# A change to a kernel

A Trainium2 kernel in Tile for eight cores. Each change is traced through the code before it is run; then its result is given, and at the end why.

## The inputs

From the reference program:

~~~python
kernel_name = 'mk_flamingo_gated_d1_seqx_r4_59e8da'
~~~

The reference program's inputs, by name, type and shape, before any split over the cores:

~~~text
x: bfloat16 [4, 512, 512]
fside_BxS2xS2_0: bfloat16 [4, 512, 512]
ctx_1024: bfloat16 [4, 512, 256]
g_xattn: bfloat16 [1]
g_ffn: bfloat16 [1]
L0_ffn_gate_w: bfloat16 [16, 512]
L0_ffn_w_gate: bfloat16 [16, 512, 352]
L0_ffn_w_up: bfloat16 [16, 512, 352]
L0_ffn_w_down: bfloat16 [16, 352, 512]
L0_ffn_ws_gate: bfloat16 [512, 704]
L0_ffn_ws_up: bfloat16 [512, 704]
L0_ffn_ws_down: bfloat16 [704, 512]
~~~

## The kernel

This version passes the check below.

~~~python
import concourse.bass as bass
from concourse import mybir
from concourse.libnrt import ArmIdentity, get_dma_mask_from_physical
F32 = mybir.dt.float32
BF = mybir.dt.bfloat16
F16 = mybir.dt.float16
I32 = mybir.dt.int32
U32 = mybir.dt.uint32
ALU = mybir.AluOpType
AF = mybir.ActivationFunctionType
AX = mybir.AxisListType
E = mybir.EngineType
GROUPS = [list(range(8))]
CORES = ("core_a", "core_b", "hbm")
PAIRS = ("core_a", "core_b")
EPS = 1e-6
LN_EPS = 1e-5
MAGIC = 1536.0
BIG = 2048.0
ROWS = 2304
MCH = [(0, 128), (128, 128), (256, 96)]
SCH = [(0, 128), (128, 128), (256, 128), (384, 128), (512, 128), (640, 64)]
def input_shard_spec():
    return {
        "x": (PAIRS, "hbm", None),
        "fside_BxS2xS2_0": (PAIRS, None, None),
        "ctx_1024": (PAIRS, None, None),
        "L0_ffn_w_gate": (CORES, None, None),
        "L0_ffn_w_up": (CORES, None, None),
        "L0_ffn_w_down": (CORES, None, None),
    }
def kernel(tc, ins, outs):
    nc = tc.nc
    V, S, G, T = nc.vector, nc.scalar, nc.gpsimd, nc.tensor
    x_in, w_in, dw_in = ins["x"], ins["fside_BxS2xS2_0"], ins["ctx_1024"]
    out = outs[0]
    phys = {ArmIdentity(k, n=128).logical: k for k in range(128)}
    def after(ins_, *events):
        for e in events:
            tc.add_manual_dep(
                ins_.ins, e.ins.name,
                mybir.DependencyInfo(mybir.DependencyClass.Sync, mybir.DependencyReason.DATA),
                reason="load order",
            )
        return ins_
    with (
        tc.sbuf_pool(name="const", bufs=1) as cp,
        tc.sbuf_pool(name="wts", bufs=1) as wp,
        tc.sbuf_pool(name="work", bufs=1) as sp,
        tc.sbuf_pool(name="rot", bufs=2) as rp,
        tc.psum_pool(name="ps", bufs=7) as pp,
        tc.psum_pool(name="fin", bufs=1) as fp,
        tc.manual_schedule(engines={E.PE, E.Activation, E.DVE, E.Pool, E.SP}),
    ):
        def st(shape, dt=F32, name=None, pool=None, **k):
            return (pool or sp).tile(shape, dt, name=name, **k)
        def ps(shape, dt=F32):
            return pp.tile(shape, dt, name="ps", tag="ps")
        def fl(t):
            return t[:].rearrange("p a b -> p (a b)")
        pid = nc.partition_id()
        x_sb = st([128, 2, 512], BF, "x_sb", wp)
        for j in range(2):
            nc.sync.dma_start(out=x_sb[:, j], in_=x_in[0, j * 128:(j + 1) * 128])
        w_sb = st([128, 4, 512], BF, "w_sb", wp)
        for c in range(2):
            nc.sync.dma_start(out=w_sb[:, 2 * c:2 * c + 2], in_=w_in[0, 256 * c:256 * c + 256].rearrange("(c p) d -> p c d", p=128))
        dw_sb = st([128, 4, 256], BF, "dw_sb", wp)
        gw_sb = st([16, 512], BF, "gw_sb", wp)
        nc.sync.dma_start(out=gw_sb[:], in_=ins["L0_ffn_gate_w"][:, :])
        gx_sb = st([128, 2], BF, "gx_sb", wp)
        nc.sync.dma_start(out=gx_sb[:, 0:1], in_=ins["g_xattn"][:].rearrange("(o k) -> o k", o=1).broadcast_to([128, 1]))
        nc.sync.dma_start(out=gx_sb[:, 1:2], in_=ins["g_ffn"][:].rearrange("(o k) -> o k", o=1).broadcast_to([128, 1]))
        par = pid % 2
        spp = nc.sync.partition_id()
        for o in range(2):
            at = ((spp + o) % 2) * 128
            nc.sync.dma_start(out=dw_sb[:, :, o * 128:o * 128 + 128], in_=dw_in[0].rearrange("(c p) i -> p c i", p=128)[:, :, bass.ds(at, 128)])
        xg = nc.dram_tensor("xg", [2560, 528], BF)
        yp = nc.dram_tensor("yp", [ROWS, 512], BF)
        e255d = nc.dram_tensor("e255d", [16, 512], BF)
        amx_all = st([128, 8, 8], F32, "amx_all")
        ama_all = st([128, 8, 3], F32, "ama_all")
        wq = st([128, 2, 514], F32, "wq")
        m_all = st([128, 8, 32], F16, "m_all")
        parts = [st([128, 8, 256], BF, f"parts{q}") for q in range(4)]
        fin_all = [st([128, 8, 256], BF, f"fin_all{q}") for q in range(4)]
        zero = st([128, 1056], BF, "zero", cp)
        V.memset(zero[:, 0:512], 0.0)
        lneps = st([128, 1], F32, "lneps", cp)
        V.memset(lneps[:], LN_EPS)
        warm = st([128, 1], F32, "warm", cp)
        def table(f):
            S.activation(warm[:], lneps[:], f)
        table(AF.Sqrt)
        iota_i = st([128, 128], I32, "iota_i", cp)
        G.iota(iota_i[:], pattern=[[1, 128]], base=0, channel_multiplier=0)
        col_i = st([128, 1], I32, "col_i", cp)
        G.iota(col_i[:], pattern=[[0, 1]], base=0, channel_multiplier=1)
        iota_f = st([128, 128], F32, "iota_f", cp)
        V.tensor_copy(iota_f[:], iota_i[:])
        col = st([128, 1], F32, "col", cp)
        V.tensor_copy(col[:], col_i[:])
        id32 = st([128, 128], F32, "id32", cp)
        V.tensor_scalar(out=id32[:], in0=iota_f[:], scalar1=col[:], scalar2=None, op0=ALU.is_equal)
        idb = st([128, 128], BF, "idb", cp)
        V.tensor_copy(idb[:], id32[:])
        id16 = st([128, 128], F16, "id16", cp)
        S.copy(id16[:], id32[:])
        hot = fp.tile([128, 512], F32, name="hot")
        def heat(n, cols=512):
            for _ in range(n):
                T.matmul(hot[:, 0:cols], zero[:, 0:128], zero[:, 0:cols], start=True, stop=True)
        heat(6)
        cc_ctx = tc.collective(
            replica_groups=GROUPS, sems=15,
            shared_outs=[amx_all[:], ama_all[:], wq[:], xg[:, :], m_all[:], e255d[:, :]]
            + [t[:] for t in parts] + [t[:] for t in fin_all],
        )
        with cc_ctx as cc:
            sems = cc.sems
            def send(i, dst, src, **kind):
                return cc.remote_dma_broadcast_einops(dst, src, remote_sem=sems[i], **kind)
            def bcast(i, dst, src, **kind):
                inc = send(i, dst, src, **kind)
                return cc.wait_inc(sems[i], inc, acquire=[dst])
            def stats(src, j, mv):
                b6 = rp.tile([128, 6], F32, name="b6")
                V.bn_stats(out=b6[:], in_=src)
                V.bn_aggr(out=mv[:, j], in_=b6[:])
            def rowbc(colt, n, b=None, lo=0):
                b = b or ps([128, n, 128])
                for c in range(n):
                    T.transpose(b[:, lo + c], colt[:, lo + c:lo + c + 1].broadcast_to([128, 128]), id32[:])
                return b
            utri = st([128, 128], F16, "utri", cp)
            G.tensor_scalar(out=utri[:], in0=iota_f[:], scalar1=col[:], scalar2=None, op0=ALU.is_gt)
            ones = st([128, 128], F16, "ones", cp)
            G.memset(ones[:], 1.0)
            nbig = st([128, 128], F16, "nbig", cp)
            G.tensor_scalar(out=nbig[:], in0=id32[:], scalar1=-BIG, scalar2=None, op0=ALU.mult)
            ut32 = st([32, 32], F16, "ut32", cp)
            G.tensor_copy(ut32[:], utri[0:32, 0:32])
            G.memset(ut32[0:16, 16:32], 0.0)
            vi = st([128, 16], I32, "vi", cp)
            G.iota(vi[:].rearrange("p (r j) -> p r j", j=2), pattern=[[128, 8], [1280, 2]], base=-1024, channel_multiplier=1)
            vc = st([128, 16], F32, "vc", cp)
            G.tensor_copy(vc[:], vi[:])
            di = st([128, 2], I32, "di", cp)
            G.iota(di[:], pattern=[[128, 2]], base=0, channel_multiplier=1)
            dump = st([128, 2], F32, "dump", cp)
            G.tensor_copy(dump[:], di[:])
            prevm = st([128, 64], F16, "prevm", cp)
            G.memset(prevm[:], 0.0)
            for r in range(1, 8):
                G.memset(prevm[:, r * 8:r * 8 + r], 1.0)
            iotaL = st([128, 128, 16], F16, "iotaL", cp)
            def iota_part(i):
                G.tensor_scalar(out=iotaL[:, 32 * i:32 * i + 32], in0=iota_i[:, 32 * i:32 * i + 32].unsqueeze(2).broadcast_to([128, 32, 16]), scalar1=-BIG, scalar2=None, op0=ALU.add)
            iota_part(0)
            iota_part(1)
            mv = st([128, 2, 2], F32, "mv")
            sd = st([128, 2], F32, "sd")
            rs = st([128, 2], F32, "rs")
            xn = st([128, 2, 512], F32, "xn")
            ax = st([128, 2, 512], F32, "ax")
            aw = st([128, 4, 512], BF, "aw")
            amx = st([128, 2, 4], F32, "amx")
            for j in range(2):
                stats(x_sb[:, j], j, mv)
                S.activation(sd[:, j:j + 1], mv[:, j, 1:2], AF.Sqrt, bias=lneps[:])
            pT = []
            for j in range(2):
                V.reciprocal(rs[:, j:j + 1], sd[:, j:j + 1])
                V.tensor_scalar(out=xn[:, j], in0=x_sb[:, j], scalar1=mv[:, j, 0:1], scalar2=rs[:, j:j + 1], op0=ALU.subtract, op1=ALU.mult)
                p = ps([128, 4, 128])
                for c in range(4):
                    T.transpose(p[:, c], xn[:, j, c * 128:(c + 1) * 128], id32[:])
                pT.append(p)
            heat(4)
            for c in range(2):
                S.activation(aw[:, 2 * c:2 * c + 2], w_sb[:, 2 * c:2 * c + 2], AF.Abs)
            ta = st([128, 2, 512], BF, "ta")
            V.tensor_tensor(out=ta[:, 0], in0=aw[:, 0], in1=aw[:, 1], op=ALU.max)
            V.tensor_reduce(out=amx[:, 0], in_=pT[0][:], axis=AX.X, op=ALU.max, apply_absolute_value=True)
            V.tensor_reduce(out=amx[:, 1], in_=pT[1][:], axis=AX.X, op=ALU.max, apply_absolute_value=True)
            got1 = bcast(0, amx_all[:], fl(amx), repeat="R p f -> S p R f")
            G.memset(zero[:, 512:1056], 0.0)
            iota_part(2)
            for j in range(2):
                S.activation(ax[:, j], xn[:, j], AF.Abs)
            t1w = st([128, 512], BF, "t1w")
            V.tensor_tensor(out=ta[:, 1], in0=aw[:, 2], in1=aw[:, 3], op=ALU.max)
            V.tensor_tensor(out=t1w[:], in0=ta[:, 0], in1=ta[:, 1], op=ALU.max)
            def colmax_t(t, n):
                p = ps([128, n, 128], BF)
                for c in range(n):
                    T.transpose(p[:, c], t[:, c * 128:(c + 1) * 128], idb[:])
                return p
            def colmax(p, n, name):
                m = st([128, n], F32, name + "m")
                V.tensor_reduce(out=m[:], in_=p[:], axis=AX.X, op=ALU.max, apply_absolute_value=True)
                m1 = st([128, n], F32, name + "m1")
                V.tensor_scalar(out=m1[:], in0=m[:], scalar1=EPS, scalar2=None, op0=ALU.max)
                r = st([128, n], F32, name + "r")
                V.reciprocal(r[:], m1[:])
                return r
            gwc = st([16, 512], F32, "gwc", cp)
            gsum = st([16, 1], F32, "gsum", cp)
            gmean = st([16, 1], F32, "gmean", cp)
            gwT = st([128, 4, 16], F32, "gwT", cp)
            cp_ = colmax_t(t1w, 4)
            gjunk = st([16, 512], BF, "gjunk", cp)
            S.activation(gjunk[:], gw_sb[:], AF.Copy, accum_out=gsum[:])
            wr = colmax(cp_, 4, "cw")
            dwT = st([128, 2, 512], BF, "dwT")
            dp = ps([128, 2, 512], BF)
            for o in range(2):
                for c in range(4):
                    T.transpose(dp[:, o, c * 128:(c + 1) * 128], dw_sb[:, c, o * 128:(o + 1) * 128], idb[:])
            S.copy(dwT[:], dp[:])
            heat(6)
            cdm = st([128, 2], F32, "cdm")
            def cd_max(o):
                V.tensor_reduce(out=cdm[:, o:o + 1], in_=dwT[:, o], axis=AX.X, op=ALU.max, apply_absolute_value=True)
            wsg = st([128, 4, 704], BF, "wsg", wp)
            nc.sync.dma_start(out=wsg[:], in_=ins["L0_ffn_ws_gate"].rearrange("(c p) i -> p c i", p=128))
            wsu = st([128, 4, 704], BF, "wsu", wp)
            after(nc.sync.dma_start(out=wsu[:], in_=ins["L0_ffn_ws_up"].rearrange("(c p) i -> p c i", p=128)), got1)
            wg, wu, wd = [], [], []
            def load_expert(k, got=None):
                a = st([128, 4, 352], BF, f"wg{k}", wp)
                ld = nc.sync.dma_start(out=a[:], in_=ins["L0_ffn_w_gate"][k].rearrange("(c p) i -> p c i", p=128))
                if got is not None:
                    after(ld, got)
                b = st([128, 4, 352], BF, f"wu{k}", wp)
                nc.sync.dma_start(out=b[:], in_=ins["L0_ffn_w_up"][k].rearrange("(c p) i -> p c i", p=128))
                c = st([128, 3, 512], BF, f"wd{k}", wp)
                nc.sync.dma_start(out=c[:, 0:2], in_=ins["L0_ffn_w_down"][k, 0:256].rearrange("(c p) h -> p c h", p=128))
                nc.sync.dma_start(out=c[0:96, 2], in_=ins["L0_ffn_w_down"][k, 256:352])
                wg.append(a); wu.append(b); wd.append(c)
            load_expert(0)
            nc.sync.dma_start(out=xg[1024:1280].rearrange("(p j) d -> p (j d)", j=2), in_=zero[:])
            def smooth(mx, n, wr, name):
                pm = st([128, n], F32, name + "pm")
                V.tensor_reduce(out=pm[:], in_=mx, axis=AX.XY, op=ALU.max)
                q = st([128, n], F32, name + "q")
                V.scalar_tensor_tensor(out=q[:], in0=pm[:], scalar=EPS, in1=wr[:], op0=ALU.max, op1=ALU.mult)
                s = st([128, n], F32, name + "s")
                S.activation(s[:], q[:], AF.Sqrt)
                s2 = st([128, n], F32, name + "s2")
                V.tensor_scalar(out=s2[:], in0=s[:], scalar1=EPS, scalar2=None, op0=ALU.max)
                r = st([128, n], F32, name + "r")
                V.reciprocal(r[:], s2[:])
                return s2, r
            s1, r1 = smooth(amx_all[:, bass.ds((pid // 2) * 2, 2)].rearrange("p r (j c) -> p c r j", c=4), 4, wr, "sm1")
            cd_max(0)
            sb = rowbc(s1, 4)
            sb2 = rowbc(s1, 4)
            rb = rowbc(r1, 4)
            heat(6)
            sbS = st([128, 512], F32, "sbS")
            rbS = st([128, 512], F32, "rbS")
            def scales(rm, sc, inv):
                V.tensor_scalar(out=sc, in0=rm, scalar1=EPS, scalar2=1.0 / 127.0, op0=ALU.max, op1=ALU.mult)
                V.reciprocal(inv, sc)
            def rowmax(mag, row, acc, n):
                junk = rp.tile([128, n], BF, name=f"junk{n}")
                V.tensor_tensor_reduce(out=junk[:], in0=mag, in1=row, scale=1.0, scalar=0.0, op0=ALU.mult, op1=ALU.max, accum_out=acc)
            def quant(src, inv, nk, eng=None):
                q = rp.tile([128, nk * 128], F16, name=f"q{nk}{eng is V}")
                if eng is V:
                    V.tensor_scalar(out=q[:], in0=src, scalar1=inv, scalar2=MAGIC, op0=ALU.mult, op1=ALU.add)
                else:
                    S.activation(q[:], src, AF.Copy, scale=inv, bias=MAGIC)
                p = ps([128, nk, 128], F16)
                for k in range(nk):
                    T.transpose(p[:, k], q[:, k * 128:(k + 1) * 128], id16[:])
                return p
            def evac(eng, dst, p):
                if eng is S:
                    S.activation(dst, p[:], AF.Copy, bias=-MAGIC)
                else:
                    V.tensor_scalar(out=dst, in0=p[:], scalar1=-MAGIC, scalar2=None, op0=ALU.add)
            ws = st([128, 2, 512], F32, "ws")
            xs = st([128, 2, 512], F32, "xs")
            wm = st([128, 2], F32, "wm")
            xm = st([128, 2], F32, "xm")
            winv = st([128, 2], F32, "winv")
            xsc = st([128, 2], F32, "xsc")
            xinv = st([128, 2], F32, "xinv")
            xqT = st([128, 4, 256], BF, "xqT")
            scales_of = lambda o: wq[:, o, 512:514]
            ints_of = lambda o: wq[:, o, 0:512].bitcast(BF).rearrange("p (k e) -> p k e", k=4)
            wsc = scales_of(0)
            w1_ = lambda t, c: t[:, c:c + 1]
            wqs = lambda i: ints_of(0)[:, :, i * 128:(i + 1) * 128]
            xq = lambda j: xqT[:, :, j * 128:(j + 1) * 128]
            def mine(t, i):
                return t[:, bass.ds(par + 2 * i, 1)].rearrange("p o d -> p (o d)")
            def w_max(i):
                rowmax(mine(aw, i), fl(sb), w1_(wm, i), 512)
            def x_max(j):
                rowmax(ax[:, j], fl(rb), w1_(xm, j), 512)
            def sc_(rm, sc):
                V.tensor_scalar(out=sc, in0=rm, scalar1=EPS, scalar2=1.0 / 127.0, op0=ALU.max, op1=ALU.mult)
            S.copy(sbS[:], fl(sb2))
            S.copy(rbS[:], fl(rb))
            G.tensor_tensor(out=ws[:, 1], in0=mine(w_sb, 1), in1=sbS[:], op=ALU.mult)
            G.tensor_tensor(out=xs[:, 0], in0=xn[:, 0], in1=rbS[:], op=ALU.mult)
            w_max(0)
            V.tensor_tensor(out=ws[:, 0], in0=mine(w_sb, 0), in1=fl(sb), op=ALU.mult)
            sc_(w1_(wm, 0), w1_(wsc, 0))
            w_max(1)
            V.reciprocal(w1_(winv, 0), w1_(wsc, 0))
            sc_(w1_(wm, 1), w1_(wsc, 1))
            x_max(0)
            V.reciprocal(w1_(winv, 1), w1_(wsc, 1))
            x_max(1)
            V.tensor_tensor(out=xs[:, 1], in0=xn[:, 1], in1=rbS[:], op=ALU.mult)
            sc_(xm[:], xsc[:])
            p0 = quant(ws[:, 0], w1_(winv, 0), 4)
            heat(1)
            p1 = quant(ws[:, 1], w1_(winv, 1), 4)
            heat(2)
            evac(S, wqs(0), p0)
            V.reciprocal(xinv[:], xsc[:])
            evac(S, wqs(1), p1)
            for arm in tc.SwitchCoreId([E.Pool], n=128):
                me = arm.logical % 8
                to = ArmIdentity(phys[arm.logical - me + (me ^ 1)], n=128).pa
                mask = get_dma_mask_from_physical(arm.pa.phys, to.phys)
                back = get_dma_mask_from_physical(to.phys, arm.pa.phys)
                cc.remote_dma(wq[:, 1], wq[:, 0], remote_sem=sems[4], pid=to.pnc, routing_id=to.rid, dma_engine_mask=mask)
                gotp = cc.wait_inc(sems[4], bin(back).count("1"), acquire=[wq[:, 1]])
            xscb_p = rowbc(xsc, 2)
            xscb = st([128, 256], F32, "xscb")
            px1 = quant(xs[:, 1], w1_(xinv, 1), 4, V)
            heat(1)
            px0 = quant(xs[:, 0], w1_(xinv, 0), 4)
            heat(1)
            S.copy(xscb[:], fl(xscb_p))
            table(AF.Silu)
            tg = st([128, 2], F32, "tg", cp)
            S.activation(tg[:], gx_sb[:], AF.Tanh)
            evac(V, xq(1), px1)
            evac(V, xq(0), px0)
            cd_max(1)
            cdm1 = st([128, 2], F32, "cdm1")
            V.tensor_scalar(out=cdm1[:], in0=cdm[:], scalar1=EPS, scalar2=None, op0=ALU.max)
            dr = st([128, 2], F32, "dr")
            V.reciprocal(dr[:], cdm1[:])
            iota_part(3)
            G.tensor_scalar(out=gmean[:], in0=gsum[:], scalar1=1.0 / 512.0, scalar2=None, op0=ALU.mult)
            G.tensor_scalar(out=gwc[:], in0=gw_sb[:], scalar1=gmean[:], scalar2=None, op0=ALU.subtract)
            aT = st([128, 2, 256], F32, "aT")
            ama = st([128, 3], F32, "ama")
            hs = st([128, 2, 2, 256], F32, "hs")
            sg = st([128, 2, 256], F32, "sg")
            hp = {}
            for o in range(2):
                for i in range(2):
                    hp[o, i] = ps([128, 256])
                    for k in range(4):
                        T.matmul(hp[o, i][:], ints_of(o)[:, k, i * 128:(i + 1) * 128], xqT[:, k], start=(k == 0), stop=(k == 3))
            def hid(o, i):
                V.scalar_tensor_tensor(out=hs[:, o, i], in0=hp[o, i][:], scalar=w1_(scales_of(o), i), in1=xscb[:], op0=ALU.mult, op1=ALU.mult)
                if i == 0:
                    S.activation(sg[:, o], hs[:, o, 0], AF.Silu)
            def unit(o):
                V.tensor_tensor(out=aT[:, o], in0=sg[:, o], in1=hs[:, o, 1], op=ALU.mult)
            def unit_max(o):
                V.tensor_reduce(out=ama[:, o:o + 1], in_=aT[:, o], axis=AX.X, op=ALU.max, apply_absolute_value=True)
            hid(0, 0)
            hid(0, 1)
            unit(0)
            hid(1, 0)
            unit_max(0)
            S.copy(ama[:, 2:3], ama[:, 0:1])
            hid(1, 1)
            unit(1)
            unit_max(1)
            pg = ps([128, 4, 16])
            for c in range(4):
                T.transpose(pg[:, c], gwc[:, c * 128:(c + 1) * 128], id32[0:16, 0:16])
            got2 = bcast(1, ama_all[:], ama[:], repeat="R p f -> S p R f")
            xT = xs[:].rearrange("p j (c q) -> p j c q", c=4)
            pxT = []
            for j in range(2):
                p = ps([128, 4, 128], BF)
                for c in range(4):
                    T.transpose(p[:, c], x_sb[:, j, c * 128:(c + 1) * 128], idb[:])
                pxT.append(p)
            S.copy(xT[:, 0], pxT[0][:])
            table(AF.Sqrt)
            S.copy(gwT[:], pg[:])
            S.copy(xT[:, 1], pxT[1][:])
            lgx_p = ps([128, 2, 16])
            def logits_x(j):
                for c in range(4):
                    T.matmul(lgx_p[:, j], xT[:, j, c], gwT[:, c], start=(c == 0), stop=(c == 3))
            heat(9)
            logits_x(0)
            heat(3)
            fl2 = st([128, 2], F32, "fl2")
            V.scalar_tensor_tensor(out=fl2[:], in0=ama[:, 0:2], scalar=EPS, in1=dr[:], op0=ALU.max, op1=ALU.mult)
            V.tensor_scalar(out=fl2[:], in0=fl2[:], scalar1=EPS * EPS, scalar2=None, op0=ALU.max)
            load_expert(1, gotp)
            wsd = st([128, 6, 512], BF, "wsd", wp)
            after(nc.sync.dma_start(out=wsd[:, 0:5], in_=ins["L0_ffn_ws_down"][0:640].rearrange("(c p) h -> p c h", p=128)), got2)
            nc.sync.dma_start(out=wsd[0:64, 5], in_=ins["L0_ffn_ws_down"][640:704])
            yz = yp[:, :].rearrange("(q p j) d -> p q (j d)", p=128, j=2)
            def zero_rows(q0, q1):
                return nc.sync.dma_start(out=yz[:, q0:q1], in_=zero[:, 0:1024].unsqueeze(1).broadcast_to([128, q1 - q0, 1024]))
            zero_rows(0, 5)
            pair = (pid // 2) * 2 + (pid + 1) % 2
            q3 = st([128, 2], F32, "q3")
            for c in range(2):
                V.tensor_scalar(out=q3[:, c:c + 1], in0=ama_all[:, bass.ds(pair, 1), 1 + c], scalar1=dr[:, c:c + 1], scalar2=fl2[:, c:c + 1], op0=ALU.mult, op1=ALU.max)
            s3 = st([128, 2], F32, "s3")
            S.activation(s3[:], q3[:], AF.Sqrt)
            r3 = st([128, 2], F32, "r3")
            V.reciprocal(r3[:], s3[:])
            asT = st([128, 2, 256], F32, "asT")
            dm = st([128, 4], F32, "dm")
            am = st([128, 2], F32, "am")
            dsc = st([128, 4], F32, "dsc")
            dinv = st([128, 4], F32, "dinv")
            asc = st([128, 2], F32, "asc")
            ainv = st([128, 2], F32, "ainv")
            dst = st([128, 4], F32, "dst")
            dqT = st([128, 2, 512], BF, "dqT")
            aqT = st([128, 2, 256], BF, "aqT")
            def ds_mul(eng, o, half):
                cs = slice(256 * half, 256 * half + 256)
                if eng is S:
                    S.activation(ws[:, o, cs], dwT[:, o, cs], AF.Copy, scale=s3[:, o:o + 1])
                else:
                    V.tensor_scalar(out=ws[:, o, cs], in0=dwT[:, o, cs], scalar1=s3[:, o:o + 1], scalar2=None, op0=ALU.mult)
            def rows(src, b):
                p = ps([128, 2, 256])
                for c in range(2):
                    for o in range(2):
                        T.transpose(p[:, c, o * 128:(o + 1) * 128], src[:, o, 256 * b + c * 128:256 * b + c * 128 + 128], id32[:])
                return p
            qd = st([128, 4, 256], F16, "qd")
            q32 = ws[:].rearrange("p a (b c) -> p (a b) c", b=2)
            def quant_pair(p, inv, dst_, engs, ev, at=None):
                q = [rp.tile([128, 256], F16, name=f"qd{engs[c] is V}")[:] if at is None else qd[:, at + c] for c in range(2)]
                t = ps([128, 2, 256], F16)
                for c in range(2):
                    if engs[c] is V:
                        V.tensor_scalar(out=q[c], in0=p[:, c], scalar1=w1_(inv, c), scalar2=MAGIC, op0=ALU.mult, op1=ALU.add)
                    else:
                        S.activation(q[c], p[:, c], AF.Copy, scale=w1_(inv, c), bias=MAGIC)
                    for k in range(2):
                        T.transpose(t[:, k, c * 128:(c + 1) * 128], q[c][:, k * 128:(k + 1) * 128], id16[:])
                    heat(1, 256)
                return t
            def ints32(eng, c):
                eng.tensor_scalar(out=q32[:, c], in0=qd[:, c], scalar1=-MAGIC, scalar2=None, op0=ALU.add)
            def row_max(p, m):
                V.tensor_reduce(out=m, in_=p[:], axis=AX.X, op=ALU.max, apply_absolute_value=True)
            ds_mul(S, 0, 0)
            ds_mul(V, 1, 0)
            for o in range(2):
                V.tensor_scalar(out=asT[:, o], in0=aT[:, o], scalar1=r3[:, o:o + 1], scalar2=None, op0=ALU.mult)
            ds_mul(S, 0, 1)
            ds_mul(S, 1, 1)
            pd0 = rows(ws, 0)
            pa0 = rows(asT, 0)
            pd1 = rows(ws, 1)
            logits_x(1)
            lgx = st([128, 2, 16], F32, "lgx")
            S.copy(lgx[:], lgx_p[:])
            row_max(pd0, dm[:, 0:2])
            row_max(pa0, am[:])
            sc_(dm[:, 0:2], dsc[:, 0:2])
            sc_(am[:], asc[:])
            V.reciprocal(dinv[:, 0:2], dsc[:, 0:2])
            V.reciprocal(ainv[:], asc[:])
            row_max(pd1, dm[:, 2:4])
            te0 = quant_pair(pd0, dinv[:, 0:2], dqT[:, :, 0:256], (S, S), V, 0)
            ints32(G, 0)
            ints32(G, 1)
            te1 = quant_pair(pa0, ainv, aqT[:], (S, V), V)
            sc_(dm[:, 2:4], dsc[:, 2:4])
            evac(V, dqT[:, :, 0:256], te0)
            V.reciprocal(dinv[:, 2:4], dsc[:, 2:4])
            V.tensor_scalar(out=dst[:], in0=dsc[:], scalar1=tg[:, 0:1], scalar2=None, op0=ALU.mult)
            dscb_p = rowbc(dst, 4)
            dscb = st([128, 512], F32, "dscb")
            gs_ = st([128, 4, 16], F32, "gs_")
            V.tensor_tensor(out=gs_[:], in0=gwT[:], in1=dst[:].unsqueeze(2).broadcast_to([128, 4, 16]), op=ALU.mult)
            te2 = quant_pair(pd1, dinv[:, 2:4], dqT[:, :, 256:512], (S, S), V, 2)
            ints32(G, 2)
            evac(V, aqT[:], te1)
            ints32(V, 3)
            evac(V, dqT[:, :, 256:512], te2)
            aq32 = asT
            S.copy(dscb[:], fl(dscb_p))
            evac(S, aq32[:], te1)
            gp = ps([128, 2, 16])
            for c in range(4):
                for k in range(2):
                    T.matmul(gp[:, k], q32[:, c, k * 128:(k + 1) * 128], gs_[:, c], start=(c == 0 and k == 0), stop=(c == 3 and k == 1))
            gq = st([128, 2, 16], F32, "gq")
            V.tensor_copy(gq[:], gp[:])
            x1 = st([128, 2, 512], F32, "x1")
            m8 = st([128, 2, 8], F32, "m8")
            i8 = st([128, 2, 8], U32, "i8")
            mv2 = st([128, 2, 2], F32, "mv2")
            sd2 = st([128, 2], F32, "sd2")
            rs2 = st([128, 2], F32, "rs2")
            nb = st([128, 2], F32, "nb")
            nrs = st([128, 2], F32, "nrs")
            xb = st([128, 2, 512], BF, "xb")
            t1 = st([128, 2, 512], F32, "t1")
            yp_ = []
            lg2 = None
            for j in range(2):
                y = ps([128, 512])
                for k in range(2):
                    T.matmul(y[:], aqT[:, k, j * 128:(j + 1) * 128], dqT[:, k], start=(k == 0), stop=(k == 1))
                yp_.append(y)
            lg2 = ps([128, 2, 16])
            for j in range(2):
                for k in range(2):
                    T.matmul(lg2[:, j], aq32[:, k, j * 128:(j + 1) * 128], gq[:, k], start=(k == 0), stop=(k == 1))
            hiT = st([128, 4, 256], BF, "hiT")
            o12 = st([128, 2, 2, 16], F32, "o12")
            own = st([128, 2, 16], F16, "own")
            lg = st([128, 2, 16], F32, "lg")
            b6 = st([128, 6], F32, "b6x")
            S.activation(t1[:, 1], yp_[1][:], AF.Copy, scale=asc[:, 1:2])
            G.tensor_tensor(out=t1[:, 1], in0=t1[:, 1], in1=dscb[:], op=ALU.mult)
            V.scalar_tensor_tensor(out=t1[:, 0], in0=yp_[0][:], scalar=asc[:, 0:1], in1=dscb[:], op0=ALU.mult, op1=ALU.mult)
            for j in range(2):
                V.scalar_tensor_tensor(out=lg[:, j], in0=lg2[:, j], scalar=asc[:, j:j + 1], in1=lgx[:, j], op0=ALU.mult, op1=ALU.add)
            V.tensor_tensor(out=x1[:, 0], in0=t1[:, 0], in1=x_sb[:, 0], op=ALU.add)
            for j in range(2):
                V.max(out=m8[:, j], in_=lg[:, j])
            V.bn_stats(out=b6[:], in_=x1[:, 0])
            for j in range(2):
                V.max_index(out=i8[:, j], in_max=m8[:, j], in_values=lg[:, j])
            V.bn_aggr(out=mv2[:, 0], in_=b6[:])
            for e in range(2):
                V.tensor_tensor(out=o12[:, e], in0=iota_f[:, 0:16].unsqueeze(1).broadcast_to([128, 2, 16]), in1=i8[:, :, e:e + 1].broadcast_to([128, 2, 16]), op=ALU.is_equal)
            V.tensor_tensor(out=own[:], in0=o12[:, 0], in1=o12[:, 1], op=ALU.add)
            bcast(2, m_all[:], fl(own), repeat="R p f -> S p R f")
            G.tensor_tensor(out=x1[:, 1], in0=t1[:, 1], in1=x_sb[:, 1], op=ALU.add)
            heat(6)
            z = st([128, 2], F32, "z")
            e2 = st([128, 2, 2], F32, "e2")
            def gather_x(j):
                return send(3, xg[1280 * j:1280 * j + 1024, 0:512].rearrange("(r p) d -> r p d", r=8), xb[:, j], repeat="R p f -> S R p f", local_sem=sems[14])
            S.activation(sd2[:, 0:1], mv2[:, 0, 1:2], AF.Sqrt, bias=lneps[:])
            V.reciprocal(rs2[:, 0:1], sd2[:, 0:1])
            V.tensor_scalar(out=xb[:, 0], in0=x1[:, 0], scalar1=mv2[:, 0, 0:1], scalar2=rs2[:, 0:1], op0=ALU.subtract, op1=ALU.mult)
            inc = gather_x(0)
            stats(x1[:, 1], 1, mv2)
            S.activation(sd2[:, 1:2], mv2[:, 1, 1:2], AF.Sqrt, bias=lneps[:])
            V.reciprocal(rs2[:, 1:2], sd2[:, 1:2])
            table(AF.Exp)
            V.tensor_scalar(out=xb[:, 1], in0=x1[:, 1], scalar1=mv2[:, 1, 0:1], scalar2=rs2[:, 1:2], op0=ALU.subtract, op1=ALU.mult)
            V.tensor_scalar(out=nrs[:], in0=rs2[:], scalar1=-1.0, scalar2=None, op0=ALU.mult)
            inc += gather_x(1)
            V.tensor_tensor(out=nb[:], in0=m8[:, :, 0], in1=nrs[:], op=ALU.mult)
            for j in range(2):
                p = ps([128, 4, 128], BF)
                for c in range(4):
                    T.transpose(p[:, c], xb[:, j, c * 128:(c + 1) * 128], idb[:])
                V.tensor_copy(hiT[:, :, j * 128:(j + 1) * 128], p[:])
                heat(2)
            for j in range(2):
                ex = rp.tile([128, 16], F32, name="ex")
                S.activation(ex[:], lg[:, j], AF.Exp, bias=nb[:, j:j + 1], scale=rs2[:, j:j + 1], accum_out=z[:, j:j + 1])
                S.activation(e2[:, j], m8[:, j, 0:2], AF.Exp, bias=nb[:, j:j + 1], scale=rs2[:, j:j + 1])
            table(AF.Silu)
            rz = st([128, 2], F32, "rz")
            V.reciprocal(rz[:], z[:])
            ew = st([128, 2, 2], F32, "ew")
            w12 = st([128, 2, 2, 16], F32, "w12")
            wown = st([128, 2, 16], F16, "wown")
            V.tensor_tensor(out=ew[:], in0=e2[:], in1=rz[:].unsqueeze(2).broadcast_to([128, 2, 2]), op=ALU.mult)
            for e in range(2):
                V.tensor_tensor(out=w12[:, e], in0=o12[:, e], in1=ew[:, :, e:e + 1].broadcast_to([128, 2, 16]), op=ALU.mult)
            V.tensor_tensor(out=wown[:], in0=w12[:, 0], in1=w12[:, 1], op=ALU.add)
            inc += send(3, xg[:, 512:528].rearrange("(j q) d -> j q d", j=2)[:, 0:1024].rearrange("j (r p) d -> r p j d", r=8), wown[:].bitcast(BF), repeat="R p j f -> S R p j f")
            aS = st([128, 6, 256], BF, "aS")
            def up_mm(wt, xT, o, n):
                p = ps([128, 256])
                for k in range(4):
                    T.matmul(p[0:n], wt[:, k, o:o + n], xT[:, k], start=(k == 0), stop=(k == 3))
                return p
            def up_act(dst, pgt, put, n):
                gs = rp.tile([128, 256], F32, name="gs")
                S.activation(gs[0:n], pgt[0:n], AF.Silu)
                V.tensor_tensor(out=dst, in0=gs[0:n], in1=put[0:n], op=ALU.mult)
            def up_piece(wt_g, wt_u, xT, dst, o, n):
                up_act(dst, up_mm(wt_g, xT, o, n), up_mm(wt_u, xT, o, n), n)
            def shared(m):
                o, n = SCH[m]
                up_piece(wsg, wsu, hiT, aS[0:n, m], o, n)
            Mk = st([128, 2, 16], F16, "Mk")
            V.tensor_copy(Mk[:].rearrange("p k (r j) -> p k r j", j=2),
                          m_all[:].rearrange("p r (j e) -> p r j e", j=2)[:, :, :, bass.ds(pid * 2, 2)].rearrange("p r j k -> p k r j"))
            Mkf = fl(Mk)
            pcnt = ps([32, 1])
            T.matmul(pcnt[:], Mkf, ones[:, 0:1], start=True, stop=True)
            cnt = st([32, 1], F16, "cnt")
            V.tensor_copy(cnt[:], pcnt[:])
            pos = ps([128, 2, 16])
            T.matmul(fl(pos), utri[:], Mkf, start=True, stop=False)
            T.matmul(fl(pos), nbig[:], Mkf, start=False, stop=False)
            T.matmul(fl(pos), cnt[:].broadcast_to([32, 128]), ut32[:], start=False, stop=True)
            sg0 = up_mm(wsg, hiT, 0, 128)
            su0 = up_mm(wsu, hiT, 0, 128)
            heat(1)
            ge = st([128, 2, 16], F32, "ge")
            V.tensor_scalar(out=ge[:], in0=pos[:], scalar1=128.0 - BIG, scalar2=None, op0=ALU.is_ge)
            lo = st([128, 2, 16], F16, "lo")
            V.scalar_tensor_tensor(out=lo[:], in0=ge[:], scalar=-128.0, in1=pos[:], op0=ALU.mult, op1=ALU.add)
            R = st([128, 2, 16, 2], F16, "R")
            G.tensor_tensor(out=R[:, :, :, 1], in0=vc[:].unsqueeze(1).broadcast_to([128, 2, 16]), in1=ge[:], op=ALU.mult)
            G.tensor_tensor(out=R[:, :, :, 0], in0=vc[:].unsqueeze(1).broadcast_to([128, 2, 16]), in1=R[:, :, :, 1], op=ALU.subtract)
            L = st([128, 2, 128, 16], F16, "L")
            idx = st([128, 2, 2], U32, "idx")
            row = st([128, 2, 2], U32, "row")
            spare = st([128, 2, 2], F32, "spare")
            xe = st([128, 2, 2, 528], BF, "xe")
            cc.wait_inc(sems[3], inc, acquire=[xg[:, :]])
            pi = [ps([128, 32, 2]) for k in range(2)]
            def slots(k, i):
                V.tensor_tensor(out=L[:, k, :, i:i + 8], in0=iotaL[:, :, i:i + 8], in1=lo[:, k, i:i + 8].unsqueeze(1).broadcast_to([128, 128, 8]), op=ALU.is_equal)
            last_gather = [None]
            def gather(k):
                for i in range(16):
                    T.matmul(pi[k][:], L[:, k, :, i], R[:, k, i].unsqueeze(1).broadcast_to([128, 32, 2]), start=(i == 0), stop=(i == 15))
                V.tensor_scalar(out=idx[:, k], in0=pi[k][:, 0], scalar1=1024.0, scalar2=None, op0=ALU.add)
                for hh in range(2):
                    last_gather[0] = G.indirect_dma_start(out=xe[:, k, hh], out_offset=None, in_=xg[:, :],
                                         in_offset=bass.IndirectOffsetOnAxis(ap=idx[:, k, hh:hh + 1], axis=0))
            slots(0, 0)
            slots(0, 8)
            slots(1, 0)
            gather(0)
            slots(1, 8)
            up_act(aS[:, 0], sg0, su0, 128)
            sg1 = up_mm(wsg, hiT, 128, 128)
            gather(1)
            after(zero_rows(5, 9), last_gather[0])
            up_act(aS[:, 1], sg1, up_mm(wsu, hiT, 128, 128), 128)
            shared(2)
            xeT = st([128, 2, 4, 256], BF, "xeT")
            aE = st([128, 2, 3, 256], BF, "aE")
            eo = st([128, 2, 2, 512], BF, "eo")
            e255 = st([128, 2, 512], BF, "e255")
            wsl = st([128, 2, 2], F32, "wsl")
            def turn(k, hh, eng):
                p = ps([128, 4, 128], BF)
                for c in range(4):
                    T.transpose(p[:, c], xe[:, k, hh, c * 128:(c + 1) * 128], idb[:])
                if eng is S:
                    S.copy(xeT[:, k, :, hh * 128:(hh + 1) * 128], p[:])
                else:
                    V.tensor_copy(xeT[:, k, :, hh * 128:(hh + 1) * 128], p[:])
            def slot_w(k):
                V.tensor_copy(wsl[:, k], xe[:, k, :, bass.ds(pid * 2 + 512 + k, 1)].bitcast(F16))
            def gate_up(k, m):
                o, n = MCH[m]
                up_piece(wg[k], wu[k], xeT[:, k], aE[0:n, k, m], o, n)
            def down_e(k, hh):
                p = ps([128, 512])
                for m, (o, n) in enumerate(MCH):
                    T.matmul(p[:], aE[0:n, k, m, hh * 128:(hh + 1) * 128], wd[k][0:n, m], start=(m == 0), stop=(m == 2))
                if hh:
                    S.activation(eo[:, k, 1], p[:], AF.Copy, scale=wsl[:, k, 1:2])
                else:
                    V.tensor_scalar(out=eo[:, k, 0], in0=p[:], scalar1=wsl[:, k, 0:1], scalar2=None, op0=ALU.mult)
                return p
            def scatter(k):
                prev = None
                for hh in (1, 0):
                    sc = G.indirect_dma_start(out=yp[:, :], out_offset=bass.IndirectOffsetOnAxis(ap=row[:, k, hh:hh + 1], axis=0),
                                              in_=eo[:, k, hh], in_offset=None, **({"compute_op": ALU.add} if k == 1 else {}))
                    if prev is not None:
                        tc.declare_no_dep(sc.ins, prev.ins, reason="rows of one expert are distinct")
                    prev = sc
            def half_mm(p, wt, o, n, hh):
                t = slice(hh * 128, hh * 128 + 128)
                for k in range(4):
                    T.matmul(p[0:n, t], wt[:, k, o:o + n], xeT[:, 0, k, t], start=(k == 0), stop=(k == 3))
            early = [(ps([128, 256]), ps([128, 256])) for m in range(2)]
            turn(0, 0, V)
            half_mm(early[0][0], wg[0], *MCH[0], 0)
            turn(0, 1, V)
            half_mm(early[0][1], wu[0], *MCH[0], 0)
            half_mm(early[1][0], wg[0], *MCH[1], 0)
            half_mm(early[1][1], wu[0], *MCH[1], 0)
            slot_w(0)
            for m in range(2):
                for p, wt in zip(early[m], (wg[0], wu[0])):
                    half_mm(p, wt, *MCH[m], 1)
                up_act(aE[:, 0, m], *early[m], 128)
            turn(1, 0, S)
            turn(1, 1, V)
            gate_up(0, 2)
            slot_w(1)
            gate_up(1, 0)
            for k in range(2):
                V.scalar_tensor_tensor(out=spare[:, k], in0=pi[k][:, 0], scalar=0.0, in1=dump[:], op0=ALU.is_equal, op1=ALU.mult)
                V.scalar_tensor_tensor(out=row[:, k], in0=pi[k][:, 0], scalar=1024.0, in1=spare[:, k], op0=ALU.add, op1=ALU.add)
            pA = down_e(0, 1)
            down_e(0, 0)
            scatter(0)
            gate_up(1, 1)
            gate_up(1, 2)
            S.copy(e255[96:128, 0], pA[96:128])
            pB = {(hh, c): ps([128, 256]) for hh in (1, 0) for c in range(2)}
            for hh, m in ((1, 0), (1, 1), (0, 0), (1, 2), (0, 1), (0, 2)):
                o, n = MCH[m]
                for c in range(2):
                    T.matmul(pB[hh, c][:], aE[0:n, 1, m, hh * 128:(hh + 1) * 128], wd[1][0:n, m, c * 256:(c + 1) * 256], start=(m == 0), stop=(m == 2))
            for hh in (1, 0):
                S.activation(eo[:, 1, hh, 0:256], pB[hh, 0][:], AF.Copy, scale=wsl[:, 1, hh:hh + 1])
                V.tensor_scalar(out=eo[:, 1, hh, 256:512], in0=pB[hh, 1][:], scalar1=wsl[:, 1, hh:hh + 1], scalar2=None, op0=ALU.mult)
            for c in range(2):
                S.copy(e255[96:128, 1, c * 256:(c + 1) * 256], pB[1, c][96:128])
            scatter(1)
            Mm = st([128, 8, 32], F16, "Mm")
            V.tensor_tensor(out=Mm[:], in0=m_all[:], in1=prevm[:, bass.ds(pid * 8, 8)].unsqueeze(2).broadcast_to([128, 8, 32]), op=ALU.mult)
            ms = st([128, 16], F32, "ms")
            V.tensor_reduce(out=ms[:], in_=Mm[:].rearrange("p r (j e) -> p e r j", j=2), axis=AX.XY, op=ALU.add)
            msh = st([128, 16], F16, "msh")
            V.tensor_copy(msh[:], ms[:])
            for m in (3, 4, 5):
                shared(m)
            pe = ps([128, 2, 16])
            for j in range(2):
                T.matmul(pe[:, j], ones[:], msh[:], start=True, stop=False)
                if j == 1:
                    T.matmul(pe[:, j], ones[:], own[:, 0], start=False, stop=False)
                T.matmul(pe[:, j], utri[:], own[:, j], start=False, stop=True)
            wvb = st([128, 2, 16], BF, "wvb")
            V.scalar_tensor_tensor(out=wvb[:], in0=pe[:], scalar=256.0, in1=wown[:], op0=ALU.is_ge, op1=ALU.mult)
            wvT = st([16, 2, 128], BF, "wvT")
            inc5 = send(5, e255d[:, :].rearrange("(r k) d -> r (k d)", k=2).unsqueeze(0), e255[127:128].rearrange("p k d -> p (k d)"), repeat="R p f -> S p R f")
            quarters = [(j, h) for j in range(2) for h in range(2)]
            def exchange(q):
                j, h = quarters[q]
                return send(6 + q, parts[q][:], yp[1280 * j:1280 * j + 1024, 256 * h:256 * h + 256], rearrange="R (S p) f -> S p R f", local_sem=sems[14])
            inc6 = [exchange(q) for q in range(3)] + [None]
            cc.wait_inc(sems[5], inc5, acquire=[e255d[:, :]])
            e255s = st([16, 512], BF, "e255s")
            nc.sync.dma_start(out=e255s[:], in_=e255d[:, :])
            fin = [ps([128, 256]) for q in range(4)]
            def down(q):
                j, h = quarters[q]
                cs = slice(256 * h, 256 * h + 256)
                for m, (o, n) in enumerate(SCH):
                    T.matmul(fin[q][:], aS[0:n, m, j * 128:(j + 1) * 128], wsd[0:n, m, cs], start=(m == 0), stop=False)
            def late(q):
                j, h = quarters[q]
                T.matmul(fin[q][:], wvT[:, j], e255s[:, 256 * h:256 * h + 256], start=False, stop=False)
            down(0)
            pv = ps([16, 2, 128], BF)
            for j in range(2):
                T.transpose(pv[:, j], wvb[:, j], idb[:])
            V.tensor_copy(wvT[:], pv[:])
            down(1)
            down(2)
            for q in range(3):
                late(q)
            def combine(q):
                j, h = quarters[q]
                cc.wait_inc(sems[6 + q], inc6[q], acquire=[parts[q][:]])
                for r in range(8):
                    T.matmul(fin[q][:], idb[:], parts[q][:, r], start=False, stop=(r == 7))
                V.scalar_tensor_tensor(out=fin_all[q][:, 0], in0=fin[q][:], scalar=tg[:, 1:2], in1=x1[:, j, 256 * h:256 * h + 256], op0=ALU.mult, op1=ALU.add)
            def deliver(qs, then=None):
                for arm in tc.SwitchCoreId([E.Pool, E.SP], n=128):
                    me = arm.logical % 8
                    base = arm.logical - me
                    dst0 = ArmIdentity(phys[base], n=128).pa
                    if then is not None and not me:
                        inc6[then] = exchange(then)
                    for q in qs:
                        j, h = quarters[q]
                        if me:
                            mask = get_dma_mask_from_physical(arm.pa.phys, dst0.phys)
                            cc.remote_dma(fin_all[q][:, me], fin_all[q][:, 0], remote_sem=sems[10 + q], pid=dst0.pnc, routing_id=dst0.rid, dma_engine_mask=mask)
                        else:
                            tot = sum(bin(get_dma_mask_from_physical(ArmIdentity(phys[base + i], n=128).pa.phys, arm.pa.phys)).count("1") for i in range(1, 8))
                            cc.wait_inc(sems[10 + q], tot, acquire=[fin_all[q][:]])
                            nc.sync.dma_start(out=out[:].rearrange("b (r j p) d -> j p (b r) d", r=2, j=2)[j, :, :, 256 * h:256 * h + 256], in_=fin_all[q][:])
                    if then is not None and me:
                        inc6[then] = exchange(then)
            combine(0)
            deliver([0], then=3)
            combine(1)
            down(3)
            late(3)
            combine(2)
            combine(3)
            deliver([1, 2, 3])
            cc.wait_inc(sems[14], 6 * G.remote_dma_broadcast_local_sem_inc, acquire_for_writing=[yp[:, :], xb[:]], block_collective=True)
~~~

## The check

Each version is built for the chip and then run in the instruction-level simulator with its race detector on. The run must end, and the outputs must be finite and agree with the reference within bounds. A version can fail by a data race, a semaphore race, a deadlock, NaN or inf, wrong values, a read of memory that it has not written, or a refusal by the build. The simulator fills memory that was never written with NaN and refuses most reads of bytes that still belong to an earlier tile. Tile gives a tile its slot at its first write; tiles of one tag take their slots in the order in which the code first writes them, while other ready work may be reordered; a deadlock over slots is found when the kernel is built.

## Change 1, to the kernel above

~~~diff
--- before.py
+++ after.py
@@ -401,7 +401,6 @@
                     T.matmul(lgx_p[:, j], xT[:, j, c], gwT[:, c], start=(c == 0), stop=(c == 3))
             heat(9)
             logits_x(0)
-            heat(3)
             fl2 = st([128, 2], F32, "fl2")
             V.scalar_tensor_tensor(out=fl2[:], in0=ama[:, 0:2], scalar=EPS, in1=dr[:], op0=ALU.max, op1=ALU.mult)
             V.tensor_scalar(out=fl2[:], in0=fl2[:], scalar1=EPS * EPS, scalar2=None, op0=ALU.max)
@@ -472,7 +471,6 @@
             pd1 = rows(ws, 1)
             logits_x(1)
             lgx = st([128, 2, 16], F32, "lgx")
-            S.copy(lgx[:], lgx_p[:])
             row_max(pd0, dm[:, 0:2])
             row_max(pa0, am[:])
             sc_(dm[:, 0:2], dsc[:, 0:2])
@@ -484,28 +482,35 @@
             ints32(G, 0)
             ints32(G, 1)
             te1 = quant_pair(pa0, ainv, aqT[:], (S, V), V)
+            S.copy(lgx[:], lgx_p[:])
+            gs_ = st([128, 4, 16], F32, "gs_")
+            gp = ps([128, 2, 16])
+            gq = st([128, 2, 16], F32, "gq")
+            def down_scale(h):
+                cs = slice(2 * h, 2 * h + 2)
+                V.tensor_scalar(out=dst[:, cs], in0=dsc[:, cs], scalar1=tg[:, 0:1], scalar2=None, op0=ALU.mult)
+                V.tensor_tensor(out=gs_[:, cs], in0=gwT[:, cs], in1=dst[:, cs].unsqueeze(2).broadcast_to([128, 2, 16]), op=ALU.mult)
+            def router_down(c):
+                for k in range(2):
+                    T.matmul(gp[:, k], q32[:, c, k * 128:(k + 1) * 128], gs_[:, c], start=(c == 0 and k == 0), stop=(c == 3 and k == 1))
             sc_(dm[:, 2:4], dsc[:, 2:4])
+            down_scale(0)
+            V.reciprocal(dinv[:, 2:4], dsc[:, 2:4])
             evac(V, dqT[:, :, 0:256], te0)
-            V.reciprocal(dinv[:, 2:4], dsc[:, 2:4])
-            V.tensor_scalar(out=dst[:], in0=dsc[:], scalar1=tg[:, 0:1], scalar2=None, op0=ALU.mult)
+            router_down(0)
+            router_down(1)
+            down_scale(1)
             dscb_p = rowbc(dst, 4)
             dscb = st([128, 512], F32, "dscb")
-            gs_ = st([128, 4, 16], F32, "gs_")
-            V.tensor_tensor(out=gs_[:], in0=gwT[:], in1=dst[:].unsqueeze(2).broadcast_to([128, 4, 16]), op=ALU.mult)
             te2 = quant_pair(pd1, dinv[:, 2:4], dqT[:, :, 256:512], (S, S), V, 2)
-            ints32(G, 2)
             evac(V, aqT[:], te1)
+            ints32(V, 2)
             ints32(V, 3)
             evac(V, dqT[:, :, 256:512], te2)
             aq32 = asT
             S.copy(dscb[:], fl(dscb_p))
             evac(S, aq32[:], te1)
-            gp = ps([128, 2, 16])
-            for c in range(4):
-                for k in range(2):
-                    T.matmul(gp[:, k], q32[:, c, k * 128:(k + 1) * 128], gs_[:, c], start=(c == 0 and k == 0), stop=(c == 3 and k == 1))
-            gq = st([128, 2, 16], F32, "gq")
-            V.tensor_copy(gq[:], gp[:])
+            router_down(2)
             x1 = st([128, 2, 512], F32, "x1")
             m8 = st([128, 2, 8], F32, "m8")
             i8 = st([128, 2, 8], U32, "i8")
@@ -517,16 +522,13 @@
             xb = st([128, 2, 512], BF, "xb")
             t1 = st([128, 2, 512], F32, "t1")
             yp_ = []
-            lg2 = None
             for j in range(2):
                 y = ps([128, 512])
                 for k in range(2):
                     T.matmul(y[:], aqT[:, k, j * 128:(j + 1) * 128], dqT[:, k], start=(k == 0), stop=(k == 1))
                 yp_.append(y)
-            lg2 = ps([128, 2, 16])
-            for j in range(2):
-                for k in range(2):
-                    T.matmul(lg2[:, j], aq32[:, k, j * 128:(j + 1) * 128], gq[:, k], start=(k == 0), stop=(k == 1))
+                if j == 0:
+                    router_down(3)
             hiT = st([128, 4, 256], BF, "hiT")
             o12 = st([128, 2, 2, 16], F32, "o12")
             own = st([128, 2, 16], F16, "own")
@@ -535,20 +537,24 @@
             S.activation(t1[:, 1], yp_[1][:], AF.Copy, scale=asc[:, 1:2])
             G.tensor_tensor(out=t1[:, 1], in0=t1[:, 1], in1=dscb[:], op=ALU.mult)
             V.scalar_tensor_tensor(out=t1[:, 0], in0=yp_[0][:], scalar=asc[:, 0:1], in1=dscb[:], op0=ALU.mult, op1=ALU.mult)
+            V.tensor_copy(gq[:], gp[:])
+            lg2 = ps([128, 2, 16])
+            for j in range(2):
+                for k in range(2):
+                    T.matmul(lg2[:, j], aq32[:, k, j * 128:(j + 1) * 128], gq[:, k], start=(k == 0), stop=(k == 1))
+            V.tensor_tensor(out=x1[:, 0], in0=t1[:, 0], in1=x_sb[:, 0], op=ALU.add)
+            V.bn_stats(out=b6[:], in_=x1[:, 0])
             for j in range(2):
                 V.scalar_tensor_tensor(out=lg[:, j], in0=lg2[:, j], scalar=asc[:, j:j + 1], in1=lgx[:, j], op0=ALU.mult, op1=ALU.add)
-            V.tensor_tensor(out=x1[:, 0], in0=t1[:, 0], in1=x_sb[:, 0], op=ALU.add)
+            V.bn_aggr(out=mv2[:, 0], in_=b6[:])
             for j in range(2):
                 V.max(out=m8[:, j], in_=lg[:, j])
-            V.bn_stats(out=b6[:], in_=x1[:, 0])
             for j in range(2):
                 V.max_index(out=i8[:, j], in_max=m8[:, j], in_values=lg[:, j])
-            V.bn_aggr(out=mv2[:, 0], in_=b6[:])
             for e in range(2):
                 V.tensor_tensor(out=o12[:, e], in0=iota_f[:, 0:16].unsqueeze(1).broadcast_to([128, 2, 16]), in1=i8[:, :, e:e + 1].broadcast_to([128, 2, 16]), op=ALU.is_equal)
             V.tensor_tensor(out=own[:], in0=o12[:, 0], in1=o12[:, 1], op=ALU.add)
             bcast(2, m_all[:], fl(own), repeat="R p f -> S p R f")
-            G.tensor_tensor(out=x1[:, 1], in0=t1[:, 1], in1=x_sb[:, 1], op=ALU.add)
             heat(6)
             z = st([128, 2], F32, "z")
             e2 = st([128, 2, 2], F32, "e2")
@@ -558,6 +564,7 @@
             V.reciprocal(rs2[:, 0:1], sd2[:, 0:1])
             V.tensor_scalar(out=xb[:, 0], in0=x1[:, 0], scalar1=mv2[:, 0, 0:1], scalar2=rs2[:, 0:1], op0=ALU.subtract, op1=ALU.mult)
             inc = gather_x(0)
+            V.tensor_tensor(out=x1[:, 1], in0=t1[:, 1], in1=x_sb[:, 1], op=ALU.add)
             stats(x1[:, 1], 1, mv2)
             S.activation(sd2[:, 1:2], mv2[:, 1, 1:2], AF.Sqrt, bias=lneps[:])
             V.reciprocal(rs2[:, 1:2], sd2[:, 1:2])
~~~

### Trace

1. The hunks in order.
   - Hunk 1 drops `heat(3)` after `logits_x(0)`, which writes only the PSUM tile `hot`.
   - Hunk 2 removes `S.copy(lgx[:], lgx_p[:])` from its old place after `logits_x(1)`.
   - Hunk 3 puts that copy after `te1`. It declares `gs_`, `gp` and `gq` earlier and splits `dst`/`gs_` into halves through `down_scale(h)`. It splits the eight `gp` matmuls into `router_down(c)`, moves the `dinv[:, 2:4]` reciprocal ahead of the `te0` evacuation, and moves `ints32` of chunk 2 from G to V.
   - Hunk 4 puts `router_down(3)` between the two `y` products and takes `lg2` out.
   - Hunk 5 places the `gq` copy and `lg2` after the `t1` operations, and reorders `x1[:, 0]`, `bn_stats`, `lg`, `bn_aggr` and `max`. The G add into `x1[:, 1]` goes.
   - Hunk 6 adds it back on V after `gather_x(0)`.

2. Hunk 1. `heat` writes `hot`, and no printed line reads `hot`. Its removal takes away no wait and no data.

3. Late `lgx` copy. Who reads `lgx` first? `V.scalar_tensor_tensor(out=lg[:, j], ... in1=lgx[:, j])`, far below the new copy. `lgx_p` is complete once `logits_x(1)` has run, and that stands before the copy. The remaining effect is that `lgx_p` keeps its "ps" slot longer, which step 4 takes up.

4. "ps" slots, seven of them. Numbering by first write from `pg`:
   - `pg` 0, `pxT0` 1, `pxT1` 2, `lgx_p` 3, `pd0` 4, `pa0` 5, `pd1` 6, `te0` 7, `te1` 8.
   - Now `gp` 9, `dscb_p` 10, `te2` 11, `y0` 12, `y1` 13, `lg2` 14. Before, the order was `dscb_p`, `te2`, `gp`, `y0`, `y1`, `lg2`, so the count is the same.

   The strictest reuse is tile n taking over from n-7:
   - `gp` follows `pxT1`, freed by `S.copy(xT[:, 1], ...)`, long past.
   - `dscb_p` follows `lgx_p`, freed by the moved copy. On S that copy stands behind the `te0` activations and `te1`'s c=0 activation. These need `pd0`, `pa0`, `dinv[:, 0:2]` and `ainv`, all made before `dscb_p` on PE and V. No cycle.
   - `te2` follows `pd0`, last read by the `te0` activations.
   - `y0` follows `pa0`, read by `te1`'s S and V quantization.
   - `y1` follows `pd1`, last read by `te2`'s two S activations, which wait on the `dinv[:, 2:4]` reciprocal on V. None of these needs `y1`.
   - `lg2` follows `te0`, freed by `evac(V, dqT[:, :, 0:256], te0)`, earlier on V.
   - The two `hiT` transposes follow `te1` (freed by `evac(S, aq32[:], te1)`) and `gp` (freed by the `gq` copy). Both stand ahead in code.

   The `ps()` calls are also in first-write order: `gp`, then `dscb_p`, then `te2`'s tile. No slot wait points forward.

5. Can PE, V and S block each other in the new order?
   - PE: `te0`, `te1`, `router_down(0)`, `(1)`, `dscb_p`, `te2`, `router_down(2)`, `y0`, `router_down(3)`, `y1`, `lg2`.
   - V: `row_max(pd1)`, the `te1` c=1 quantization, `sc_`, `down_scale(0)`, reciprocal, evacuation of `te0`, `down_scale(1)`, evacuation of `te1` to `aqT`, `ints32` 2 and 3, evacuation of `te2`, `t1[:, 0]`, the `gq` copy, and so on.
   - `router_down(0)` needs `gs_[:, 0]` from `down_scale(0)` and `q32[:, 0]` from G. G needs `qd[:, 0]` from S, already issued.
   - `down_scale(0)` needs nothing from `router_down`.
   - `dscb_p` waits on `down_scale(1)`, which on V stands behind the evacuation of `te0` only; its transposes precede on PE.
   - `ints32(V, 2)` needs `qd[:, 2]` from S, which needs `pd1` and the reciprocal earlier on V.
   - `router_down(2)` needs that V write. V reads nothing that `router_down(2)` writes before the `gq` copy.
   - V's `t1[:, 0]` needs `y0` and `dscb`. The S copy of `dscb_p` needs only PE's earlier transposes. `lg2` then needs `gq`, and V reaches `gq` after `y0`. No loop closes.

6. Operands of the split. `q32` maps (a b) onto `ws`, so chunk 2 is `ws[:, 1, 0:256]`. Could `ints32(V, 2)` overwrite data still wanted? Those columns were read by `rows(ws, 0)` into `pd0`; chunk 3 and chunk 1 columns by `rows(ws, 1)` into `pd1`. Both transposes come before, and Tile tracks the write-after-read. V reads fp16 and writes fp32 in SBUF, which the old `ints32(V, 3)` form also is, and the Trainium skill's SBUF page lets every engine but TensorE write there. `down_scale(0)` covers `dst[:, 0:2]`, `gs_[:, 0:2]`; `down_scale(1)` covers 2:4. `dsc[:, 0:2]` and `dsc[:, 2:4]` are both written by `sc_` beforehand. The broadcast shape `[128, 2, 16]` matches both sides. `tg` is written by the earlier Tanh. `rowbc(dst, 4)` reads after both halves.

7. Does the spread-out accumulation in `gp` survive? First trip, c=0 k=0: `start` true, columns 0..15. c=0 k=1: `start` false, columns 16..31. Trips c=1, 2 and 3 have no start; the last, c=3 k=1, has stop.
   The Trainium skill's PSUM page says that the first-matmul flag clears the bits of the whole 2 KiB bank over the quadrants written, and that a matmul without it overwrites where the bit is clear and adds where it is set. So k=1 overwrites on c=0, then both halves add.
   The question is whether an intervening start falls into that bank. Between the pieces PE writes `dscb_p`, `te2`, `hot`, `y0`; each is another tile, and PSUM tiles are padded to a bank. `gp` stays live until `V.tensor_copy(gq[:], gp[:])`, so its bank is not handed on. The sum over c is the same set as before.

8. `lg2` after the `t1` operations. Readers of `gq` follow its copy. `aq32` is `asT`, rewritten by `evac(S, aq32[:], te1)` after `pa0` read it. V and S both read `te1`'s bank; Tile serializes two engines in one bank within a tensor, so no collision arises.

9. Statistics reorder. `bn_stats` fills `b6` from `x1[:, 0]` after the add; `bn_aggr` reads it later. Between them only `lg` is written. `stats(x1[:, 1], ...)` uses another tile named `b6` in `rp`, so nothing overwrites `b6x`.

10. `x1[:, 1]` on V. Its inputs are `t1[:, 1]`, made by S and multiplied by G, and `x_sb`. G's multiply is issued before `bcast(2, ...)`, so V waits only for work ahead of the exchange. `gather_x(0)` sends `xb[:, 0]`, which the add does not touch. The first reader of `x1[:, 1]` is the `stats` call directly after; `xb[:, 1]` and `combine` come later. Both SBUF inputs start at partition 0. V does read the preceding V result in the next instruction, where the Trainium skill's VectorE page warns that the drain does not make this safe; Tile emits the semaphores for tracked accesses. Removing the G add takes no send or `wait_inc` with it, and no increment count changes.

11. Weighing. No fault was found. The riskiest new access is the accumulation in `gp` held open across other PE work; it closes on the single `start=(c == 0 and k == 0)` and on a private bank until the `gq` copy. Second is `lgx_p` held longer, closed by the copy standing on S ahead of anything that depends on `dscb_p`. The forecast is a pass, with values the same as before.

Verdict before the run: it passes the check (chance of passing: 90 in 100).

### Result

The version passed the check.

## Why change 1 passed

A near version read memory that it had not written, or went out of bounds:

~~~text
concourse.bass_interp.WorkerFailure: Worker process crashed during simulation: 1 (exit code 1), 2 (exit code 1), 3 (exit code 1), 4 (exit code 1), 5 (exit code 1), 6 (exit code 1), 7 (exit code 1), 8 (exit code 1)
Worker 1 raised RuntimeError: Attempt to read data for sbuf tensor gq_835 (id: 123) accessed memory that's uninitialized
(The other workers' errors are in this exception's `raised`, and on stderr.)
~~~

From that version to this one:

~~~diff
--- before.py
+++ after.py
@@ -523,5 +523,4 @@
             t1 = st([128, 2, 512], F32, "t1")
             yp_ = []
-            lg2 = None
             for j in range(2):
                 y = ps([128, 512])
@@ -531,8 +530,4 @@
                 if j == 0:
                     router_down(3)
-            lg2 = ps([128, 2, 16])
-            for j in range(2):
-                for k in range(2):
-                    T.matmul(lg2[:, j], aq32[:, k, j * 128:(j + 1) * 128], gq[:, k], start=(k == 0), stop=(k == 1))
             hiT = st([128, 4, 256], BF, "hiT")
             o12 = st([128, 2, 2, 16], F32, "o12")
@@ -544,4 +539,8 @@
             V.scalar_tensor_tensor(out=t1[:, 0], in0=yp_[0][:], scalar=asc[:, 0:1], in1=dscb[:], op0=ALU.mult, op1=ALU.mult)
             V.tensor_copy(gq[:], gp[:])
+            lg2 = ps([128, 2, 16])
+            for j in range(2):
+                for k in range(2):
+                    T.matmul(lg2[:, j], aq32[:, k, j * 128:(j + 1) * 128], gq[:, k], start=(k == 0), stop=(k == 1))
             V.tensor_tensor(out=x1[:, 0], in0=t1[:, 0], in1=x_sb[:, 0], op=ALU.add)
             V.bn_stats(out=b6[:], in_=x1[:, 0])
~~~

The easiest place to break was `gq`. The change moves `V.tensor_copy(gq[:], gp[:])` below the `t1` operations, while its only readers, the `lg2` matmuls, used to stand above them. Tile takes dependencies from the order in which the code writes accesses, so a matmul written before the copy has no producer to wait for.

The near version kept `lg2` after the `y` loop, ahead of the copy. It stopped with "Attempt to read data for sbuf tensor gq_835 ... uninitialized". No other printed instruction reads `gq`, so the refused read is an `lg2` matmul. The passing version puts `lg2 = ps([128, 2, 16])` and its matmuls directly below the copy, which gives the read-after-write edge. The rule rests on Tile's tracing of accesses; the message confirms the unwritten read.

The sum copied is also complete: `router_down(3)` is issued before the copy, only `start=(c == 0 and k == 0)` clears bits, and the other PE writes in between go to other tiles in other banks. `x1[:, 1]` is added before `stats(x1[:, 1], 1, mv2)` reads it.

On a chip. No chip run of this version is shown, and a pass in the simulator leaves that open.

The trace in hindsight. The forecast was right. Step 8 decides it: "Readers of `gq` follow its copy". It is stated in a line without quoting the copy and the matmul, and step 11 ranks other accesses as riskiest, though this is the order the near version broke. Step 5 is false in one place: `down_scale(1)` is said to stand on V "behind the evacuation of `te0` only"; V also has the `te1` c=1 quantization, `sc_`, `down_scale(0)` and the `dinv[:, 2:4]` reciprocal ahead, as the step's own list shows. The cycle argument still holds. The slot numbers of step 4 recount correctly, `pg` 0 to `lg2` 14. The pass settles, for the simulator, the doubts about slots and about `gp` held open.

To carry over. When a copy out of PSUM is moved later in a Tile kernel, check that every reader of its destination is still written after it in the code, since a reader written earlier gets no wait on that copy.
